# A change to a kernel

A Trainium2 kernel in Tile for eight cores. Each change is traced through the code before it is run; then its result is given, and at the end why.

## The inputs

From the reference program:

~~~python
kernel_name = 'mk_macaron_d1_jaxref_r8_faab82'
_drawn_inputs = setup_float32
def setup_float32(seed: int=0):
    np.random.seed(seed)
    _w = jnp.asarray
    def _L0_attn_setup():
        import jax, jax.numpy as jnp
        import numpy as np
        B, S, D = (2, 256, 256)
        H, HD = (16, 128)
        NEG_INF = -1e+30
        def _rope_tables(seq_len, head_dim):
            freqs = 1.0 / 10000.0 ** (np.arange(0, head_dim, 2, dtype=np.float32) / head_dim)
            pos = np.arange(seq_len, dtype=np.float32)
            ang = np.outer(pos, freqs)
            return (jnp.asarray(np.cos(ang)), jnp.asarray(np.sin(ang)))
        def _apply_rope(x, cos, sin):
            x1 = x[..., 0::2]
            x2 = x[..., 1::2]
            rx1 = x1 * cos - x2 * sin
            rx2 = x1 * sin + x2 * cos
            return jnp.stack([rx1, rx2], axis=-1).reshape(x.shape)
        key = jax.random.key(0)
        ks = jax.random.split(key, 5)
        scale = 1.0 / np.sqrt(D)
        return {'x': jax.random.normal(ks[0], (B, S, D), dtype=jnp.float32), 'Wq': jax.random.normal(ks[1], (D, H * HD), dtype=jnp.float32) * scale, 'Wk': jax.random.normal(ks[2], (D, H * HD), dtype=jnp.float32) * scale, 'Wv': jax.random.normal(ks[3], (D, H * HD), dtype=jnp.float32) * scale, 'Wo': jax.random.normal(ks[4], (H * HD, D), dtype=jnp.float32) * scale}
    _L0_attn_in = _L0_attn_setup()
    def _L0_ffn_setup():
        import jax, jax.numpy as jnp
        import numpy as np
        NUM_EXPERTS = 4
        key = jax.random.key(0)
        k1, k2, k3 = jax.random.split(key, 3)
        B, N, H = (8, 256, 256)
        E = NUM_EXPERTS
        I = H * 4 // E
        x = jax.random.normal(k1, (B, N, H), dtype=jnp.float32)
        gate_up_proj = jax.random.normal(k2, (E, H, 2 * I), dtype=jnp.float32) * 0.02
        down_proj = jax.random.normal(k3, (E, I, H), dtype=jnp.float32) * 0.02
        return {'x': x, 'gate_up_proj': gate_up_proj, 'down_proj': down_proj}
    _L0_ffn_in = _L0_ffn_setup()
    _d = {'L0_attn_x': _L0_attn_in['x'], 'L0_attn_Wq': _L0_attn_in['Wq'], 'L0_attn_Wk': _L0_attn_in['Wk'], 'L0_attn_Wv': _L0_attn_in['Wv'], 'L0_attn_Wo': _L0_attn_in['Wo'], 'L0_ffn_gate_up_proj': _L0_ffn_in['gate_up_proj'], 'L0_ffn_down_proj': _L0_ffn_in['down_proj']}
    _x0 = _d['L0_attn_x']
    _d['L0_attn_x'] = jax.random.normal(jax.random.fold_in(jax.random.key(0), 1), (4, 1024, 256), dtype=_x0.dtype)
    del _x0
    return _d
def setup_float32(seed=0):
    import zlib
    import numpy as np
    out = dict(_drawn_inputs(seed))
    spreads = {}
    factors = {'L0_ffn_gate_up_proj': 3.498, 'L0_ffn_down_proj': 3.497}
    for name, (base, spread) in spreads.items():
        noise = np.random.default_rng([zlib.crc32(name.encode()), seed]).standard_normal(out[name].shape)
        drawn = base * np.exp(spread * noise) if base else spread * noise
        out[name] = jnp.asarray(drawn.astype(out[name].dtype))
    for name, factor in factors.items():
        out[name] = (out[name] * factor).astype(out[name].dtype)
    return out
def setup_inputs():
    return {k: jnp.asarray(v).astype(jnp.bfloat16) for k, v in setup_float32(0).items()}
~~~

## The kernel

This version passes the check below.

~~~python
import contextlib
import numpy as np
import ml_dtypes
import concourse.bass as bass
from concourse import mybir
from concourse.replica_groups import get_cc_xor_peer_info
BF = mybir.dt.bfloat16
F32 = mybir.dt.float32
I32 = mybir.dt.int32
AF = mybir.ActivationFunctionType
OP = mybir.AluOpType
ET = mybir.EngineType
P = 128
S = 1024
D = 256
NH = 8
SCALE = 1.0 / np.sqrt(128.0)
EPS = 1e-5
GRAM = 2.0 ** -7
LIMIT = 78.0
def input_shard_spec():
    return {}
def _tables():
    freqs = 1.0 / 10000.0 ** (np.arange(0, P, 2, dtype=np.float32) / P)
    ang = np.outer(np.arange(S, dtype=np.float32), freqs)
    cos, sin = np.cos(ang).T, np.sin(ang).T
    c = np.repeat(cos, 2, axis=0)
    s = np.repeat(sin, 2, axis=0)
    s[0::2] *= -1.0
    return np.concatenate([c, s], axis=1).astype(ml_dtypes.bfloat16)
def _recompute(tc, ins, out, tab_d, id_d):
    nc = tc.nc
    x, wq, wk, wv, wo = (ins["L0_attn_" + n] for n in ("x", "Wq", "Wk", "Wv", "Wo"))
    gup, dnp = ins["L0_ffn_gate_up_proj"], ins["L0_ffn_down_proj"]
    with (
        tc.tile_pool(name="fc", bufs=1) as fc,
        tc.tile_pool(name="fw", bufs=2) as fw,
        tc.tile_pool(name="fs", bufs=2, space=bass.MemoryType.PSUM) as fs,
        tc.tile_pool(name="fm", bufs=2, space=bass.MemoryType.PSUM) as fm,
        tc.tile_pool(name="ft", bufs=2, space=bass.MemoryType.PSUM) as ft,
    ):
        def wide(shape):
            return fs.tile(shape, F32, name="fs", tag="fs")
        def mid(shape):
            return fm.tile(shape, F32, name="fm", tag="fm")
        ident = fc.tile([P, P], BF, name="f_ident")
        nc.gpsimd.dma_start(out=ident[:], in_=id_d[:, :])
        tab = fc.tile([P, 2, S], BF, name="f_tab")
        nc.gpsimd.dma_start(out=tab[:], in_=tab_d[:, :].rearrange("p (c s) -> p c s", c=2))
        gu = fc.tile([P, 4, 2, 512], BF, name="f_gu")
        dn = fc.tile([P, 4, 2, D], BF, name="f_dn")
        for e in range(4):
            nc.gpsimd.dma_start(out=gu[:, e], in_=gup[e, :, :].rearrange("(k p) f -> p k f", p=P))
            nc.gpsimd.dma_start(out=dn[:, e], in_=dnp[e, :, :].rearrange("(k p) f -> p k f", p=P))
        nhalf = fc.tile([P, 1], F32, name="f_nhalf")
        nc.gpsimd.memset(nhalf[:], -0.5)
        xs = fc.tile([P, 8, D], BF, name="f_xs")
        x1 = fc.tile([P, 8, D], F32, name="f_x1")
        ys = fc.tile([P, 8, D], BF, name="f_ys")
        h2T = fc.tile([P, 2, S], BF, name="f_h2T")
        qT = fc.tile([P, S], BF, name="f_qT")
        kT = fc.tile([P, S], BF, name="f_kT")
        v_sb = fc.tile([P, 8, P], BF, name="f_v")
        ctxT = fc.tile([P, S], BF, name="f_ctxT")
        mask = fc.tile([P, 8, S], BF, name="f_mask")
        nc.gpsimd.memset(mask[:], 0.0)
        for i in range(8):
            nc.gpsimd.affine_select(out=mask[:, i, :], in_=mask[:, i, :], pattern=[[-1, S]], compare_op=OP.is_ge, fill=-1e30, base=i * P, channel_multiplier=1)
        def norm_flip(src):
            st = fw.tile([P, 6], F32, name="f_st")
            mv = fw.tile([P, 2], F32, name="f_mv")
            nc.vector.bn_stats(out=st[:], in_=src)
            nc.vector.bn_aggr(out=mv[:], in_=st[:])
            rs = fw.tile([P, 1], F32, name="f_rs")
            nc.vector.tensor_scalar(out=rs[:], in0=mv[:, 1:2], scalar1=EPS, scalar2=None, op0=OP.add)
            nc.gpsimd.tensor_tensor(out=rs[:], in0=rs[:], in1=nhalf[:], op=OP.pow)
            h = fw.tile([P, D], BF, name="f_h")
            nc.vector.tensor_scalar(out=h[:], in0=src, scalar1=mv[:, 0:1], scalar2=rs[:], op0=OP.subtract, op1=OP.mult)
            ps = ft.tile([P, 2, P], BF, name="ft", tag="ft")
            for k in range(2):
                nc.tensor.transpose(out=ps[:, k, :], in_=h[:, k * P:(k + 1) * P], identity=ident[:])
            return ps
        def at(t, i):
            return t[:, bass.ds(i, 1), :].rearrange("p a d -> p (a d)")
        def ffn(src, dst):
            with tc.For_i(0, 4) as e:
                hT = fw.tile([P, 2, 256], BF, name="f_hT")
                for f in range(2):
                    nc.scalar.copy(out=hT[:, :, f * P:(f + 1) * P], in_=norm_flip(at(src, 2 * e + f))[:])
                g_ps = wide([P, 4, 256])
                for c in range(4):
                    for k in range(2):
                        nc.tensor.matmul(g_ps[:, c, :], lhsT=at(gu[:, :, k, c * P:(c + 1) * P], e), rhs=hT[:, k, :], start=(k == 0), stop=(k == 1))
                th = fw.tile([P, 2, 256], F32, name="f_th")
                nc.scalar.activation(th[:], g_ps[:, 0:2], AF.Tanh, scale=0.5)
                nc.vector.scalar_tensor_tensor(out=th[:], in0=th[:], scalar=1.0, in1=g_ps[:, 0:2], op0=OP.add, op1=OP.mult)
                it = fw.tile([P, 2, 256], BF, name="f_it")
                nc.vector.tensor_tensor(out=it[:], in0=g_ps[:, 2:4], in1=th[:], op=OP.mult)
                for f in range(2):
                    d_ps = mid([P, D])
                    for c in range(2):
                        nc.tensor.matmul(d_ps[:], lhsT=it[:, c, f * P:(f + 1) * P], rhs=at(dn[:, :, c, :], e), start=(c == 0), stop=(c == 1))
                    nc.vector.scalar_tensor_tensor(out=at(dst, 2 * e + f), in0=d_ps[:], scalar=0.25, in1=at(src, 2 * e + f), op0=OP.mult, op1=OP.add)
        with tc.For_i(0, 4) as b:
            xv = x[bass.ds(b, 1), :, :].rearrange("b (f p e) d -> e p (b f) d", f=2, e=4)
            ov = out[bass.ds(b, 1), :, :].rearrange("b (f p e) d -> e p (b f) d", f=2, e=4)
            for e in range(4):
                nc.gpsimd.dma_start(out=xs[:, 2 * e:2 * e + 2, :], in_=xv[e])
            ffn(xs, x1)
            hv = h2T[:].rearrange("p k (f q e) -> p k e f q", f=2, e=4)
            with tc.For_i(0, 4) as e:
                for f in range(2):
                    nc.vector.tensor_copy(out=hv[:, :, bass.ds(e, 1), f, :].rearrange("p k e q -> p k (e q)"), in_=norm_flip(at(x1, 2 * e + f))[:])
            with tc.For_i(0, 2048, P) as c0:
                wh = fw.tile([P, 3, 2, P], BF, name="f_wh")
                for n, w in enumerate((wq, wk, wv)):
                    nc.gpsimd.dma_start(out=wh[:, n], in_=w[:, bass.ds(c0, P)].rearrange("(k p) f -> p k f", p=P))
                woh = fw.tile([P, D], BF, name="f_woh")
                nc.gpsimd.dma_start(out=woh[:], in_=wo[bass.ds(c0, P), :])
                for n, dst in enumerate((qT, kT)):
                    qb = fw.tile([P, S], BF, name="f_qb")
                    for t in range(2):
                        ps = mid([P, 512])
                        for k in range(2):
                            nc.tensor.matmul(ps[:], lhsT=wh[:, n, k, :], rhs=h2T[:, k, t * 512:(t + 1) * 512], start=(k == 0), stop=(k == 1))
                        nc.scalar.copy(out=qb[:, t * 512:(t + 1) * 512], in_=ps[:])
                    qs = fw.tile([P, S], BF, name="f_qs")
                    a = qb[:].rearrange("(i two) f -> i two f", two=2)
                    s = qs[:].rearrange("(i two) f -> i two f", two=2)
                    nc.gpsimd.dma_start(out=s[:, 0], in_=a[:, 1])
                    nc.gpsimd.dma_start(out=s[:, 1], in_=a[:, 0])
                    nc.vector.tensor_tensor(out=qb[:], in0=qb[:], in1=tab[:, 0, :], op=OP.mult)
                    nc.vector.tensor_tensor(out=qs[:], in0=qs[:], in1=tab[:, 1, :], op=OP.mult)
                    nc.vector.tensor_tensor(out=dst[:], in0=qb[:], in1=qs[:], op=OP.add)
                for j in range(8):
                    ps = mid([P, P])
                    for k in range(2):
                        nc.tensor.matmul(ps[:], lhsT=h2T[:, k, j * P:(j + 1) * P], rhs=wh[:, 2, k, :], start=(k == 0), stop=(k == 1))
                    nc.scalar.copy(out=v_sb[:, j, :], in_=ps[:])
                with tc.For_i(0, 8) as i:
                    ps = wide([P, S])
                    for a in range(0, S, 512):
                        nc.tensor.matmul(ps[:, a:a + 512], lhsT=qT[:, bass.ds(i * P, P)], rhs=kT[:, a:a + 512], start=True, stop=True)
                    sc = fw.tile([P, S], F32, name="f_sc")
                    nc.vector.scalar_tensor_tensor(out=sc[:], in0=ps[:], scalar=float(SCALE), in1=at(mask, i), op0=OP.mult, op1=OP.add)
                    m = fw.tile([P, 1], F32, name="f_m")
                    nc.vector.reduce_max(out=m[:], in_=sc[:], axis=mybir.AxisListType.X)
                    nc.vector.tensor_scalar(out=m[:], in0=m[:], scalar1=-1.0, scalar2=None, op0=OP.mult)
                    pe = fw.tile([P, S], BF, name="f_pe")
                    l = fw.tile([P, 1], F32, name="f_l")
                    nc.scalar.activation(pe[:], sc[:], AF.Exp, bias=m[:], accum_out=l[:])
                    nc.vector.reciprocal(out=l[:], in_=l[:])
                    pT = fw.tile([P, 8, P], BF, name="f_pT")
                    for j in range(8):
                        tp = ft.tile([P, P], BF, name="ft", tag="ft")
                        nc.tensor.transpose(out=tp[:], in_=pe[:, j * P:(j + 1) * P], identity=ident[:])
                        nc.vector.tensor_copy(out=pT[:, j, :], in_=tp[:])
                    cps = mid([P, P])
                    for j in range(8):
                        nc.tensor.matmul(cps[:], lhsT=pT[:, j, :], rhs=v_sb[:, j, :], start=(j == 0), stop=(j == 7))
                    cx = fw.tile([P, P], BF, name="f_cx")
                    nc.vector.tensor_scalar(out=cx[:], in0=cps[:], scalar1=l[:], scalar2=None, op0=OP.mult)
                    tp = ft.tile([P, P], BF, name="ft", tag="ft")
                    nc.tensor.transpose(out=tp[:], in_=cx[:], identity=ident[:])
                    nc.scalar.copy(out=ctxT[:, bass.ds(i * P, P)], in_=tp[:])
                cv = ctxT[:].rearrange("p (f q e) -> p e f q", f=2, e=4)
                for e in range(4):
                    for f in range(2):
                        ps = mid([P, D])
                        nc.tensor.matmul(ps[:], lhsT=cv[:, e, f, :], rhs=woh[:], start=True, stop=True)
                        nc.vector.tensor_tensor(out=x1[:, 2 * e + f, :], in0=x1[:, 2 * e + f, :], in1=ps[:], op=OP.add)
            ffn(x1, ys)
            for e in range(4):
                nc.gpsimd.dma_start(out=ov[e], in_=ys[:, 2 * e:2 * e + 2, :])
def kernel(tc, ins, outs):
    nc = tc.nc
    out = outs[0]
    tab_d = nc.inline_tensor(_tables(), name="rope_tab")
    id_d = nc.inline_tensor(np.eye(P).astype(ml_dtypes.bfloat16), name="ident_tab")
    with tc.tile_pool(name="outer", bufs=1) as op_:
        flag = op_.tile([1, 1], I32, name="flag")
        _fast(tc, ins, out, tab_d, id_d, flag)
        bad = nc.values_load(flag[0:1, 0:1], min_val=0, max_val=1 << 17, skip_runtime_bounds_check_because="only compared with zero")
        with tc.If(bad > 0, preferred_fallthrough_block=False):
            _recompute(tc, ins, out, tab_d, id_d)
def _fast(tc, ins, out, tab_d, id_d, flag):
    nc = tc.nc
    x, wq, wk, wv, wo = (ins["L0_attn_" + n] for n in ("x", "Wq", "Wk", "Wv", "Wo"))
    gup, dnp = ins["L0_ffn_gate_up_proj"], ins["L0_ffn_down_proj"]
    with (
        tc.tile_pool(name="const", bufs=1) as cp,
        tc.tile_pool(name="work", bufs=2) as wp,
        tc.tile_pool(name="ptp", bufs=3) as ptp,
        tc.tile_pool(name="sps", bufs=2, space=bass.MemoryType.PSUM) as sp_,
        tc.tile_pool(name="mps", bufs=2, space=bass.MemoryType.PSUM) as mp_,
        tc.tile_pool(name="small", bufs=2, space=bass.MemoryType.PSUM) as smallp,
    ):
        def s_ps(shape, dtype=F32):
            return sp_.tile(shape, dtype, name="s", tag="s")
        def m_ps(shape, dtype=F32):
            return mp_.tile(shape, dtype, name="m", tag="m")
        def small(shape, dtype=F32):
            return smallp.tile(shape, dtype, name="small", tag="small")
        pid = nc.sync.partition_id()
        bidx = pid // 2
        par = pid % 2
        x_sb = cp.tile([P, 4, D], BF, name="x_sb")
        xb = x[bass.ds(bidx, 1), :, :].rearrange("b (k q e r) d -> e r q (b k) d", k=4, e=2, r=2)
        def xload(k0, k1):
            for e in range(2):
                nc.sync.dma_start(out=x_sb[e * 64:(e + 1) * 64, k0:k1, :], in_=xb[e, bass.ds(par, 1), :, k0:k1, :].rearrange("r q k d -> (r q) k d"))
        apid = nc.scalar.partition_id()
        apar = nc.scalar.snap(apid % 2)
        nc.scalar.dma_start(
            out=x_sb[64:128, 0:1, :],
            in_=x[bass.ds(apid // 2, 1), :, :].rearrange("b (k q e r) d -> e r q (b k) d", k=4, e=2, r=2)[1, bass.ds(apar, 1), :, 0:1, :].rearrange("r q k d -> (r q) k d"),
        )
        nc.sync.dma_start(out=x_sb[0:64, 0:1, :], in_=xb[0, bass.ds(par, 1), :, 0:1, :].rearrange("r q k d -> (r q) k d"))
        xload(1, 4)
        ident = cp.tile([P, P], BF, name="ident")
        nc.scalar.dma_start(out=ident[:], in_=id_d[:, :])
        gu2 = cp.tile([P, 2, 2, 512], BF, name="gu2")
        for e in range(2):
            nc.sync.dma_start(out=gu2[:, e], in_=gup[bass.ds(par + 2 * e, 1), :, :].rearrange("e (k p) f -> p (e k) f", p=P))
        dn2 = cp.tile([P, 2, 2, D], BF, name="dn2")
        for e in range(2):
            nc.sync.dma_start(out=dn2[:, e], in_=dnp[bass.ds(par + 2 * e, 1), :, :].rearrange("e (k p) f -> p (e k) f", p=P))
        wg = cp.tile([P, 2, 2, 256], BF, name="wg")
        for i, w in enumerate((wq, wk)):
            nc.sync.dma_start(out=wg[:, i], in_=w[:, bass.ds(pid * 256, 256)].rearrange("(k p) f -> p k f", p=P))
        wq_sb = cp.tile([P, 2, 1024], BF, name="wq_sb")
        wk_sb = cp.tile([P, 2, 1024], BF, name="wk_sb")
        wv_sb = cp.tile([P, 2, 1024], BF, name="wv_sb")
        for w_sb, w in ((wv_sb, wv), (wq_sb, wq), (wk_sb, wk)):
            nc.sync.dma_start(out=w_sb[:], in_=w[:, bass.ds(par * 1024, 1024)].rearrange("(k p) f -> p k f", p=P))
        tab = cp.tile([P, 2, S], BF, name="tab")
        nc.sync.dma_start(out=tab[:], in_=tab_d[:, :].rearrange("p (c s) -> p c s", c=2))
        wo_sb = cp.tile([P, NH, D], BF, name="wo_sb")
        vpar = nc.vector.partition_id() % 2
        v_own = nc.vector.snap(vpar)
        v_peer = nc.vector.snap(1 - vpar)
        early = cp.tile([P, 2], F32, name="early")
        nc.vector.memset(early[:, bass.ds(v_own, 1)], 0.0)
        nc.vector.memset(early[:, bass.ds(v_peer, 1)], 0.0)
        nhalf = cp.tile([P, 4], F32, name="nhalf")
        nc.gpsimd.memset(nhalf[:], -0.5)
        zero = cp.tile([P, 512], BF, name="zero")
        nc.vector.memset(zero[:], 0.0)
        warm = cp.tile([P, 4], F32, name="warm")
        nc.scalar.activation(warm[:], nhalf[:], AF.Silu)
        x1 = cp.tile([P, 4, D], F32, name="x1")
        hx = cp.tile([P, 4, D], BF, name="hx")
        hr = cp.tile([P, 4, D], BF, name="hr")
        h2T = [cp.tile([P, 2, 256], BF, name="h2T%d" % b) for b in range(4)]
        qT = cp.tile([P, NH, S], BF, name="qT")
        kT = cp.tile([P, NH, S], BF, name="kT")
        v_sb = cp.tile([P, 8, NH, 130], BF, name="v_sb")
        nc.gpsimd.memset(v_sb[:, :, :, 128:129], 1.0)
        ctxT = cp.tile([P, NH, S], BF, name="ctxT")
        rl = cp.tile([P, NH, 8], F32, name="rl")
        rbuf = cp.tile([P, 4, D], BF, name="rbuf")
        wsb = cp.tile([P, 4, D], BF, name="wsb")
        ybuf = cp.tile([P, 4, D], BF, name="ybuf")
        gbuf = cp.tile([P, 4, 8, D], BF, name="gbuf")
        nc.vector.memset(flag[:], 0)
        ones = cp.tile([P, P], BF, name="ones")
        peak = cp.tile([P, 8, 4], F32, name="peak")
        fscale = cp.tile([P, 1], F32, name="fscale")
        safe = cp.tile([P, 1], F32, name="safe")
        root32 = cp.tile([P, 4], F32, name="root32")
        nc.gpsimd.memset(root32[:], 1.0 / 32)
        tabg = cp.tile([P, 2, S], BF, name="tabg")
        nc.gpsimd.memset(ones[:], 1.0)
        def stats(src, n):
            st = wp.tile([P, n, 6], F32, name="st", tag="st%d" % n, bufs=4)
            mv = wp.tile([P, n, 2], F32, name="mv", tag="mv%d" % n, bufs=4)
            for k in range(n):
                nc.vector.bn_stats(out=st[:, k, :], in_=src[:, k, :])
            for k in range(n):
                nc.vector.bn_aggr(out=mv[:, k, :], in_=st[:, k, :])
            return mv
        def rstd(mv, n):
            rs = wp.tile([P, n], F32, name="rs", tag="rs%d" % n, bufs=4)
            nc.vector.tensor_scalar(out=rs[:], in0=mv[:, :, 1], scalar1=EPS, scalar2=None, op0=OP.add)
            nc.gpsimd.tensor_tensor(out=rs[:], in0=rs[:], in1=nhalf[:, :n], op=OP.pow)
            return [(mv[:, k, 0:1], rs[:, k:k + 1]) for k in range(n)]
        def apply(dst, src, ms, eng=nc.vector):
            eng.tensor_scalar(out=dst, in0=src, scalar1=ms[0], scalar2=ms[1], op0=OP.subtract, op1=OP.mult)
        def popcount(v):
            return bin(v).count("1")
        def peer(arm, xor):
            return get_cc_xor_peer_info(arm.logical, xor, node_id_4=arm.node_id_4)
        def send(cc, sem, arm, xor, dst, src):
            pi = peer(arm, xor)
            cc.remote_dma(dst, src, remote_sem=cc.sems[sem], pid=pi.peer_pid, routing_id=pi.peer_routing_id, dma_engine_mask=pi.peer_dma_mask)
        def swap(cc, sem, dst, src):
            for arm in tc.SwitchCoreId([ET.Pool], n=128):
                send(cc, sem, arm, 1, dst, src)
                cc.wait_inc(cc.sems[sem], popcount(peer(arm, 1).peer_dma_mask), acquire=[dst])
        def flip_in(h):
            ps = small([P, 2, P], BF)
            for k in range(2):
                nc.tensor.transpose(out=ps[:, k, :], in_=h[:, k * P:(k + 1) * P], identity=ident[:])
            return ps
        def ffn_up(hT):
            gu_ps = m_ps([P, 4, 2, 64])
            for c in range(4):
                for e in range(2):
                    for k in range(2):
                        nc.tensor.matmul(gu_ps[:, c, e, :], lhsT=gu2[:, e, k, c * P:(c + 1) * P], rhs=hT[:, k, e * 64:(e + 1) * 64], start=(k == 0), stop=(k == 1))
            return gu_ps
        def ffn_down(d_ps, it):
            for e in range(2):
                for c in range(2):
                    nc.tensor.matmul(d_ps[e * 64:(e + 1) * 64, :], lhsT=it[:, c, e, :], rhs=dn2[:, e, c, :], start=(c == 0), stop=(c == 1))
        def front(b, cc):
            src, dst = x_sb[:, b, :], x1[:, b, :]
            v = {}
            def ln_stats(o):
                v["st"] = wp.tile([P, 6], F32, name="st", tag="st", bufs=8)
                v["mv"] = wp.tile([P, 2], F32, name="mv", tag="mv", bufs=8)
                nc.vector.bn_stats(out=v["st"][:], in_=o)
                nc.vector.bn_aggr(out=v["mv"][:], in_=v["st"][:])
            def ln_eps():
                v["rs"] = wp.tile([P, 1], F32, name="rs", tag="rs", bufs=8)
                nc.vector.tensor_scalar(out=v["rs"][:], in0=v["mv"][:, 1:2], scalar1=EPS, scalar2=None, op0=OP.add)
            def ln_pow():
                nc.gpsimd.tensor_tensor(out=v["rs"][:], in0=v["rs"][:], in1=nhalf[:, :1], op=OP.pow)
            def ln_apply(o, eng=nc.vector):
                v["h"] = wp.tile([P, D], BF, name="h", tag="h", bufs=6)
                apply(v["h"][:], o, (v["mv"][:, 0:1], v["rs"][:]), eng)
            def t_flip():
                v["ps"] = flip_in(v["h"])
            def t_c():
                v["hT"] = wp.tile([P, 2, P], BF, name="hT", tag="hT", bufs=4)
                nc.scalar.copy(out=v["hT"][:], in_=v["ps"][:])
            def t_d():
                v["gu"] = ffn_up(v["hT"])
            def t_e():
                v["th"] = wp.tile([P, 2, 2, 64], F32, name="th1", tag="th1", bufs=4)
                nc.scalar.activation(v["th"][:], v["gu"][:, 0:2], AF.Silu)
            def t_f():
                v["it"] = wp.tile([P, 2, 2, 64], BF, name="it1", tag="it1", bufs=4)
                nc.vector.tensor_tensor(out=v["it"][:], in0=v["gu"][:, 2:4], in1=v["th"][:], op=OP.mult)
            def t_g():
                v["d"] = s_ps([P, D])
                ffn_down(v["d"], v["it"])
            def t_h():
                nc.vector.scalar_tensor_tensor(out=dst, in0=v["d"][:], scalar=0.5, in1=src, op0=OP.mult, op1=OP.add)
            def t_i():
                ln_stats(dst)
                ln_eps()
            def t_o():
                nc.scalar.copy(out=hx[:, b], in_=v["ps"][:].rearrange("p k q -> p (k q)"))
            def t_p():
                swap(cc, b, hr[:, b], hx[:, b])
            to = h2T[b][:].rearrange("p k (q e r) -> p r k e q", r=2, e=2)
            def t_q():
                nc.scalar.copy(out=to[:, bass.ds(apar, 1)].rearrange("p r k e q -> p (r k) e q"), in_=hx[:, b].rearrange("p (k e q) -> p k e q", k=2, e=2))
            def t_r():
                nc.vector.tensor_copy(out=to[:, bass.ds(v_peer, 1)].rearrange("p r k e q -> p (r k) e q"), in_=hr[:, b].rearrange("p (k e q) -> p k e q", k=2, e=2))
            return dict(
                S=lambda: (ln_stats(src), ln_eps()), R=ln_eps, P=ln_pow, a=lambda: ln_apply(src, nc.vector), b=t_flip, c=t_c, d=t_d, e=t_e, f=t_f, g=t_g,
                h=t_h, i=t_i, l=ln_pow, m=lambda: ln_apply(dst), n=t_flip, o=t_o, p=t_p, q=t_q, r=t_r,
            )
        def score_bound(cc):
            v = {}
            def gram(i):
                if i == 0:
                    v["g"] = small([P, 4, P])
                for h in range(2):
                    for k in range(2):
                        w = wg[:, i, k, h * P:(h + 1) * P]
                        nc.tensor.matmul(v["g"][:, 2 * i + h, :], lhsT=w, rhs=w, start=(k == 0), stop=(k == 1))
            def evac(n):
                v["a"] = wp.tile([P, 4, P], BF, name="gram", tag="gram", bufs=2)
                if n == 0:
                    nc.scalar.mul(out=v["a"][:], in_=v["g"][:], mul=GRAM)
                else:
                    nc.scalar.copy(out=v["a"][:], in_=v["g"][:])
            def square():
                v["g"] = small([P, 4, P])
                for n in range(4):
                    nc.tensor.matmul(v["g"][:, n, :], lhsT=v["a"][:, n, :], rhs=v["a"][:, n, :], start=True, stop=True)
            def square_elems():
                v["sq"] = wp.tile([P, 4, P], BF, name="gramsq", bufs=1)
                nc.scalar.activation(v["sq"][:], v["g"][:], AF.Square)
            def col_sums():
                v["c"] = small([P, 4])
                for n in range(4):
                    nc.tensor.matmul(v["c"][:, n:n + 1], lhsT=v["sq"][:, n, :], rhs=ones[:, 0:1], start=True, stop=True)
            def z0():
                v["cb"] = wp.tile([P, 4], BF, name="colsum", bufs=1)
                nc.vector.tensor_copy(out=v["cb"][:], in_=v["c"][:])
            def z1():
                v["t"] = small([P, 4])
                nc.tensor.matmul(v["t"][:], lhsT=ones[:], rhs=v["cb"][:], start=True, stop=True)
            def z2():
                v["r"] = wp.tile([P, 4], F32, name="root", bufs=1)
                nc.vector.tensor_scalar(out=v["r"][:], in0=v["t"][:], scalar1=2.0 ** -120, scalar2=None, op0=OP.max)
            def z3():
                nc.gpsimd.tensor_tensor(out=v["r"][:], in0=v["r"][:], in1=root32[:], op=OP.pow)
            def b0():
                cc.remote_dma_broadcast_einops(peak[:], v["r"][:], remote_sem=cc.sems[12], repeat="R p f -> S p R f")
            def c0():
                cc.wait_inc(cc.sems[12], 16, acquire=[peak[:]])
            def z4():
                mx = wp.tile([P, 2], F32, name="peakmax", bufs=1)
                nc.vector.tensor_reduce(out=mx[:], in_=peak[:].rearrange("p r (i h) -> p i r h", i=2), op=OP.max, axis=mybir.AxisListType.XY)
                nc.vector.tensor_tensor(out=safe[:], in0=mx[:, 0:1], in1=mx[:, 1:2], op=OP.mult)
                nc.vector.reciprocal(out=safe[:], in_=safe[:])
                nc.vector.tensor_scalar(out=safe[:], in0=safe[:], scalar1=float(LIMIT * GRAM / (1.04 * D * SCALE)), scalar2=1.0, op0=OP.mult, op1=OP.min)
                nc.vector.tensor_scalar(out=flag[:], in0=safe[0:1, :], scalar1=1.0, scalar2=None, op0=OP.is_lt)
                nc.vector.tensor_scalar(out=fscale[:], in0=safe[:], scalar1=float(SCALE), scalar2=None, op0=OP.mult)
            def t0():
                nc.vector.tensor_scalar(out=tabg[:], in0=tab[:], scalar1=safe[:], scalar2=None, op0=OP.mult)
            return dict(
                G0=lambda: gram(0), G1=lambda: gram(1), E0=lambda: evac(0), E1=lambda: evac(1), E2=lambda: evac(2), H0=square, H1=square, H2=square,
                U0=square_elems, Y0=col_sums, Z0=z0, Z1=z1, Z2=z2, Z3=z3, Z4=z4, B0=b0, C0=c0, T0=t0,
            )
        def proj_mm(h, t, i, qb, ev=True):
            w_sb = (wq_sb, wk_sb)[i]
            ps = m_ps([P, 512])
            for c in range(2):
                for k in range(2):
                    nc.tensor.matmul(ps[:, c * 256:(c + 1) * 256], lhsT=w_sb[:, k, h * P:(h + 1) * P], rhs=h2T[2 * t + c][:, k, :], start=(k == 0), stop=(k == 1))
            if ev:
                nc.scalar.copy(out=qb[:, i], in_=ps[:])
            return ps
        def qb_tile():
            return wp.tile([P, 2, 512], BF, name="qb", tag="qb", bufs=4)
        def rope_a(qb, t):
            qs = rope_swap(qb)
            return qs, rope_cos(qb, t)
        def rope_swap(qb):
            qs = wp.tile([P, 2, 512], BF, name="qs", tag="qs", bufs=4)
            a = qb[:].rearrange("(i two) c f -> i two c f", two=2)
            s = qs[:].rearrange("(i two) c f -> i two c f", two=2)
            nc.sync.dma_start(out=s[:, 0], in_=a[:, 1])
            nc.sync.dma_start(out=s[:, 1], in_=a[:, 0])
            return qs
        def rope_cos(qb, t, tab=tabg):
            cos = tab[:, 0:1, t * 512:(t + 1) * 512].broadcast_to([P, 2, 512])
            qc = wp.tile([P, 2, 512], BF, name="qc", tag="qc", bufs=3)
            nc.gpsimd.tensor_tensor(out=qc[:], in0=qb[:], in1=cos, op=OP.mult)
            return qc
        def rope_b(h, t, qs, qc, tab=tabg):
            sin = tab[:, 1:2, t * 512:(t + 1) * 512].broadcast_to([P, 2, 512])
            nc.vector.tensor_tensor(out=qs[:], in0=qs[:], in1=sin, op=OP.mult)
            for i, dst in enumerate((qT, kT)):
                nc.vector.tensor_tensor(out=dst[:, h, t * 512:(t + 1) * 512], in0=qc[:, i], in1=qs[:, i], op=OP.add)
        def proj_v(i, c, ev=True):
            ps = m_ps([P, 512])
            for k in range(2):
                nc.tensor.matmul(ps[:], lhsT=h2T[i // 2][:, k, (i % 2) * P:(i % 2 + 1) * P], rhs=wv_sb[:, k, c * 512:(c + 1) * 512], start=(k == 0), stop=(k == 1))
            if ev:
                v_evac(i, c, ps)
            return ps
        def v_evac(i, c, ps):
            eng = nc.scalar.copy if c else nc.vector.tensor_copy
            eng(out=v_sb[:, i, c * 4:c * 4 + 4, 0:128], in_=ps[:].rearrange("p (h d) -> p h d", d=P))
        mark = {}
        order = "A0 A1 A2 B0 A3 C0 A4 B1 A5 C1 A6 A7 B2 B3 C2 B4 B5 B6 B7 C3 C4 C5 C6 C7".split()
        items = [(int(o[1]), "AB".index(o[0])) for o in order if o[0] in "AB"]
        def raw(u):
            return (u.h, u.q0 // 512) in items[:4]
        class Unit:
            def __init__(self, h, q0, nt):
                self.h, self.q0, self.nt, self.t0 = h, q0, nt, q0 // P
                kt = list(range(self.t0 + nt))
                w = {j: min(nt, self.t0 + nt - j) * P for j in kt}
                groups, cur, tot = [], [], 0
                for j in kt:
                    if tot + w[j] > 1024:
                        groups.append(cur)
                        cur, tot = [], 0
                    cur.append(j)
                    tot += w[j]
                groups.append(cur)
                self.w, self.groups = w, groups[::-1]
                self.total = sum(w.values())
                self.off, self.col, self.pv, self.cx = 0, {}, None, None
            def start(self):
                self.pt = ptp.tile([P, 1920 + 128], BF, name="pt", tag="pt")
            def scores(self, g):
                h, pt, qe = self.h, self.pt, self.q0 + self.nt * P
                ps = s_ps([P, 1024])
                o, off = 0, self.off
                for j in self.groups[g]:
                    w = self.w[j]
                    mark["pe"] = nc.tensor.matmul(ps[:, o:o + w], lhsT=kT[:, h, j * P:(j + 1) * P], rhs=qT[:, h, qe - w:qe], start=True, stop=True).ins
                    self.col[j] = off + o + w - self.nt * P
                    o += w
                nc.scalar.activation(pt[:, off:off + o], ps[:, 0:o], AF.Exp, bias=-6.0, scale=fscale[:] if raw(self) else float(SCALE))
                dg = [j for j in self.groups[g] if j >= self.t0]
                for a in range(0, len(dg), 2):
                    j = dg[a]
                    step = self.w[j]
                    c0 = self.col[j] + (j - self.t0) * P
                    v = pt[:, c0:c0 + 2 * step].rearrange("p (a b) -> p a b", b=step)[:, :, 0:P]
                    nc.gpsimd.affine_select(out=v, in_=v, pattern=[[0, 2], [1, P]], compare_op=OP.is_ge, fill=0.0, base=0, channel_multiplier=-1)
                self.off += o
            def context(self, i):
                h = self.h
                i2, ii = divmod(i, 2)
                if i == 0:
                    self.cx = wp.tile([P, 4, P], BF, name="cx", tag="cx", bufs=3)
                if ii == 0:
                    self.pv = small([P, 2, 130])
                pv = self.pv
                js = list(range(self.t0 + i + 1))
                for n, j in enumerate(js):
                    c0 = self.col[j] + i * P
                    nc.tensor.matmul(pv[:, ii, 0:129], lhsT=self.pt[:, c0:c0 + P], rhs=v_sb[:, j, h, 0:129], start=(n == 0), stop=(n == len(js) - 1))
                if ii:
                    a = self.t0 + i2 * 2
                    r = rl[:, h, a:a + 2]
                    nc.vector.reciprocal(out=r, in_=pv[:, :, 128])
                    mark["dve"] = nc.vector.tensor_tensor(out=self.cx[:, i2 * 2:i2 * 2 + 2, :], in0=pv[:, :, 0:128], in1=r.unsqueeze(2).broadcast_to([P, 2, P]), op=OP.mult).ins
            def flip(self):
                tp = small([P, 4, P], BF)
                for i in range(self.nt):
                    nc.tensor.transpose(out=tp[:, i, :], in_=self.cx[:, i, :], identity=ident[:])
                nb = self.nt // 2
                nc.vector.tensor_copy(
                    out=ctxT[:, self.h, self.q0:self.q0 + self.nt * P].rearrange("p (b r e q) -> p b e r q", b=nb, r=2, e=2),
                    in_=tp[:, 0:self.nt].rearrange("p a f -> p (a f)").rearrange("p (b q e r) -> p b e r q", b=nb, r=2, e=2),
                )
        part = {}
        def wo_mm(b, h0, h1):
            po = m_ps([P, 2, D])
            for r in range(2):
                for h in range(h0, h1):
                    nc.tensor.matmul(po[:, r, :], lhsT=ctxT[:, h, b * 256 + r * P:b * 256 + (r + 1) * P], rhs=wo_sb[:, h, :], start=(h == h0), stop=(h == h1 - 1))
            own = po[:, bass.ds(v_own, 1), :].rearrange("p r d -> p (r d)")
            oth = po[:, bass.ds(v_peer, 1), :].rearrange("p r d -> p (r d)")
            if h1 < NH:
                po_o = wp.tile([P, D], F32, name="part_o", tag="part_o", bufs=1)
                po_p = wp.tile([P, D], F32, name="part_p", tag="part_p", bufs=1)
                nc.vector.tensor_copy(out=po_p[:], in_=oth)
                nc.vector.tensor_tensor(out=po_o[:], in0=own, in1=x1[:, b], op=OP.add)
                part[b] = (po_o, po_p)
                return
            ow = wp.tile([P, D], F32, name="ow", tag="ow", bufs=2)
            if b in part:
                po_o, po_p = part[b]
                nc.vector.tensor_tensor(out=wsb[:, b], in0=oth, in1=po_p[:], op=OP.add)
                nc.vector.tensor_tensor(out=ow[:], in0=own, in1=po_o[:], op=OP.add)
            else:
                nc.vector.tensor_copy(out=wsb[:, b], in_=oth)
                nc.vector.tensor_tensor(out=ow[:], in0=own, in1=x1[:, b], op=OP.add)
            part[b] = ow
        def post(b, cc):
            ow = part[b]
            swap(cc, 4 + b, rbuf[:, b], wsb[:, b])
            yield
            yield
            x2 = wp.tile([P, D], F32, name="x2", tag="x2", bufs=2)
            nc.vector.tensor_tensor(out=x2[:], in0=ow[:], in1=rbuf[:, b], op=OP.add)
            h3 = wp.tile([P, D], BF, name="h3", tag="h3", bufs=2)
            (ms,) = rstd(stats(x2[:].unsqueeze(1), 1), 1)
            yield
            if b < 2:
                yield
            apply(h3[:], x2[:], ms)
            yield
            ps = flip_in(h3)
            hT = wp.tile([P, 2, P], BF, name="hT3", tag="hT3", bufs=2)
            nc.scalar.copy(out=hT[:], in_=ps[:])
            yield
            gu_ps = ffn_up(hT)
            th = wp.tile([P, 2, 2, 64], F32, name="th", tag="th", bufs=2)
            nc.scalar.activation(th[:], gu_ps[:, 0:2], AF.Tanh, scale=0.5)
            nc.vector.scalar_tensor_tensor(out=th[:], in0=th[:], scalar=1.0, in1=gu_ps[:, 0:2], op0=OP.add, op1=OP.mult)
            it = wp.tile([P, 2, 2, 64], BF, name="it", tag="it", bufs=2)
            nc.vector.tensor_tensor(out=it[:], in0=gu_ps[:, 2:4], in1=th[:], op=OP.mult)
            yield
            d_ps = m_ps([P, D])
            ffn_down(d_ps, it)
            nc.vector.scalar_tensor_tensor(out=ybuf[:, b], in0=d_ps[:], scalar=0.25, in1=x2[:], op0=OP.mult, op1=OP.add)
            yield
            for arm in tc.SwitchCoreId([ET.Pool, ET.SP] + [ET.Activation] * (b == 3), n=128):
                me = arm.logical % 8
                send(cc, 8 + b, arm, me, gbuf[:, b, me, :], ybuf[:, b])
                if me == 0:
                    n = sum(popcount(get_cc_xor_peer_info(arm.logical ^ m, m, node_id_4=arm.node_id_4).peer_dma_mask) for m in range(8))
                    cc.wait_inc(cc.sems[8 + b], n, acquire=[gbuf[:, b]])
                    for e in range(2):
                        (nc.scalar if e and b == 3 else nc.sync).dma_start(
                            out=out[:, b * 256:(b + 1) * 256, :].rearrange("b (q e r) d -> e q b (r d)", e=2, r=2)[e],
                            in_=gbuf[e * 64:(e + 1) * 64, b].rearrange("q (b r) d -> q b (r d)", r=2),
                        )
            yield
        with tc.collective(replica_groups=[list(range(8))], shared_outs=[hr[:], rbuf[:], gbuf[:], peak[:]], sems=13) as cc:
            spec = dict(A=(0, 4), B=(512, 2), C=(768, 2))
            units = [Unit(int(o[1]), *spec[o[0]]) for o in order]
            use = [n for n, o in enumerate(order) if o[0] in "AB"]
            last = {k: max(n for n, o in enumerate(order) if o[0] == k) for k in "ABC"}
            pend = []
            state = dict(nproj=0)
            def project():
                n = state["nproj"]
                state["nproj"] += 1
                if n >= len(items):
                    return
                h, t = items[n]
                qb = qb_tile()
                yield
                for i in range(2):
                    proj_mm(h, t, i, qb)
                    yield
                pend.append((h, t, *rope_a(qb, t)))
            def rope_fin():
                if pend:
                    rope_b(*pend.pop(0))
            def run(g):
                for _ in g:
                    pass
            def v_tile(i):
                for c in range(2):
                    proj_v(i, c)
            seq = (
                "S0 P0 S1 a0 P1 S3 z z z z z b0 c0 a1 P3 S2 z z z z z d0 a3 b1 P2 e0 z b3 c1 f0 c3 z z z d1 a2 g0 e1 d3 f1 G0 h0 e3 b2 G1 i0 c2 g1 E0 f3 d2 l0 h1 H0 i1 "
                "e2 g3 E1 m0 l1 f2 z z n0 h3 H1 o0 m1 z g2 E2 i3 p0 n1 q0 h2 z H2 o1 l3 i2 q1 U0 p1 m3 r0 z z z z z z Y0 l2 n3 V01 Z0 o3 m2 q3 Z1 V00 p3 r1 W01 Z2 n2 "
                "W00 Z3 z J00 o2 q2 p2 z J01 K00 r3 B0 z J11 K01 z J10 D0 r2 M0 K11 z J21 K10 z J20 D1 K21 C0 z J30 K20 M1 Z4 J31 D2 K30 N0 V40 K31 D3 V41 W40 M2 N1 "
                "W41 V50 V51 W50 M3 W51 N2 V60 V61 W60 W61 N3 V70 V71 W70 W71 T0 V31 V30 W31 W30 V20 V21 W20 W21 V10 V11 W10 W11 "
            ).split()
            fr = [front(b, cc) for b in range(4)]
            bound = score_bound(cc)
            hold = {}
            def task(n):
                k, i = n[0], int(n[1]) if len(n) > 1 else 0
                if k == "z":
                    spin(1, 256)
                elif k == "V":
                    hold[n[1:]] = proj_v(i, int(n[2]), False)
                elif k == "W":
                    v_evac(i, int(n[2]), hold[n[1:]])
                elif k == "J":
                    hold["J" + n[1:]] = proj_mm(*items[i], int(n[2]), None, False)
                elif k == "K":
                    if "qb%d" % i not in hold:
                        hold["qb%d" % i] = qb_tile()
                    nc.scalar.copy(out=hold["qb%d" % i][:, int(n[2])], in_=hold["J" + n[1:]][:])
                elif k == "D":
                    hold["qs%d" % i] = rope_swap(hold["qb%d" % i])
                elif k == "M":
                    hold["qc%d" % i] = rope_cos(hold["qb%d" % i], items[i][1], tab if i < 4 else tabg)
                elif k == "N":
                    rope_b(*items[i], hold["qs%d" % i], hold["qc%d" % i], tab if i < 4 else tabg)
                elif k in "GEHUYZBCT":
                    bound[n]()
                else:
                    fr[i][k]()
            with tc.manual_schedule(engines={ET.PE, ET.Activation, ET.DVE, ET.Pool}):
                idle = s_ps([P, 1024])
                def spin(n, w):
                    for _ in range(n):
                        nc.tensor.matmul(idle[:, 0:w], lhsT=zero[:, 0:P], rhs=zero[:, 0:w], start=True, stop=True)
                spin(14, 512)
                for n in seq:
                    task(n)
            state["nproj"] = 4
            LEAD = 5
            vq = []
            posts = []
            def tick():
                with contextlib.ExitStack() as es:
                    for i in mark.values():
                        es.enter_context(tc.issue_after(i))
                    for p in list(posts):
                        try:
                            next(p)
                        except StopIteration:
                            posts.remove(p)
            prev = pprev = None
            for n, u in enumerate(units):
                if n == 4:
                    nc.sync.dma_start(out=wo_sb[:], in_=wo[bass.ds(par * 1024, 1024), :].rearrange("(h p) f -> p h f", p=P))
                pj = project() if state["nproj"] < len(use) and use[state["nproj"]] <= n + LEAD else iter(())
                next(pj, None)
                u.start()
                nctx = prev.nt if prev else 0
                per = max(1, nctx // 2)
                for g in range(2):
                    u.scores(g)
                    if g == 0 and pprev:
                        pprev.flip()
                    for i in range(g * per, min(nctx, (g + 1) * per)):
                        prev.context(i)
                        if i == g * per and g == 0:
                            rope_fin()
                    if g == 0 and not prev:
                        rope_fin()
                    next(pj, None)
                    if n >= 1 and vq:
                        proj_v(*vq.pop(0))
                    tick()
                next(pj, None)
                pprev, prev = prev, u
                if n == last['A'] + 2:
                    for b in range(2):
                        wo_mm(b, 0, NH)
                        posts.append(post(b, cc))
                if n == last['B'] + 2:
                    wo_mm(2, 0, NH)
                    posts.append(post(2, cc))
                if n == 23:
                    wo_mm(3, 0, 6)
            pprev.flip()
            for g in range(2):
                prev.context(g)
            prev.flip()
            while posts:
                tick()
            wo_mm(3, 6, NH)
            last = post(3, cc)
            next(last)
            idle2 = s_ps([P, 512])
            for _ in range(12):
                nc.tensor.matmul(idle2[:], lhsT=zero[:, 0:P], rhs=zero[:], start=True, stop=True)
            for _ in last:
                pass
~~~

## The check

Each version is built for the chip and then run in the instruction-level simulator with its race detector on. The run must end, and the outputs must be finite and agree with the reference within bounds. A version can fail by a data race, a semaphore race, a deadlock, NaN or inf, wrong values, a read of memory that it has not written, or a refusal by the build. The simulator fills memory that was never written with NaN and refuses most reads of bytes that still belong to an earlier tile. Tile gives a tile its slot at its first write; tiles of one tag take their slots in the order in which the code first writes them, while other ready work may be reordered; a deadlock over slots is found when the kernel is built. The race detector takes semaphore waits and drains, with what follows from them, as order. Queue order serves between TensorE's matmuls and transposes, except in the row-tile case below; on another engine it does not order a compute instruction's write after an earlier compute instruction's read, whatever the distance. It also counts as data races, when nothing orders them, two engines on one PSUM bank and 32-partition quadrant, reads included; two matmuls from different row tiles of one tiling mode into one bank and quadrant; and two Pool instructions in which different Q7 cores both read or both write the same 16 partitions, the cores being counted from each operand's start partition. A wait on an engine's compute instruction covers its earlier compute instructions. Most reads of SBUF or PSUM bytes last written under another tensor's name are refused, padding included.

## Change 1, to the kernel above

~~~diff
--- before.py
+++ after.py
@@ -463,7 +463,7 @@
         order = "A0 A1 A2 B0 A3 C0 A4 B1 A5 C1 A6 A7 B2 B3 C2 B4 B5 B6 B7 C3 C4 C5 C6 C7".split()
         items = [(int(o[1]), "AB".index(o[0])) for o in order if o[0] in "AB"]
         def raw(u):
-            return (u.h, u.q0 // 512) in items[:4]
+            return (u.h, u.q0 // 512) in items[:1]
         class Unit:
             def __init__(self, h, q0, nt):
                 self.h, self.q0, self.nt, self.t0 = h, q0, nt, q0 // P
@@ -620,10 +620,10 @@
                 for c in range(2):
                     proj_v(i, c)
             seq = (
-                "S0 P0 S1 a0 P1 S3 z z z z z b0 c0 a1 P3 S2 z z z z z d0 a3 b1 P2 e0 z b3 c1 f0 c3 z z z d1 a2 g0 e1 d3 f1 G0 h0 e3 b2 G1 i0 c2 g1 E0 f3 d2 l0 h1 H0 i1 "
-                "e2 g3 E1 m0 l1 f2 z z n0 h3 H1 o0 m1 z g2 E2 i3 p0 n1 q0 h2 z H2 o1 l3 i2 q1 U0 p1 m3 r0 z z z z z z Y0 l2 n3 V01 Z0 o3 m2 q3 Z1 V00 p3 r1 W01 Z2 n2 "
-                "W00 Z3 z J00 o2 q2 p2 z J01 K00 r3 B0 z J11 K01 z J10 D0 r2 M0 K11 z J21 K10 z J20 D1 K21 C0 z J30 K20 M1 Z4 J31 D2 K30 N0 V40 K31 D3 V41 W40 M2 N1 "
-                "W41 V50 V51 W50 M3 W51 N2 V60 V61 W60 W61 N3 V70 V71 W70 W71 T0 V31 V30 W31 W30 V20 V21 W20 W21 V10 V11 W10 W11 "
+                "S0 P0 S1 a0 P1 S2 z z z z z b0 c0 a1 P2 S3 z z z z z d0 a2 b1 P3 e0 z b2 c1 f0 c2 z z z d1 a3 g0 e1 d2 f1 G0 h0 e2 b3 G1 i0 c3 g1 E0 f2 d3 l0 h1 H0 i1 "
+                "e3 g2 E1 m0 l1 f3 z z n0 h2 H1 o0 m1 z g3 q0 i2 p0 E2 n1 h3 o1 l2 z z z H2 i3 q1 p1 U0 m2 r0 z z z z z z n2 l3 Y0 o2 V11 Z0 q2 m3 p2 Z1 V10 r1 W11 Z2 "
+                "n3 Z3 W10 z J00 o3 B0 q3 r2 z J01 K00 p3 z J11 K01 z J10 D0 M0 K11 r3 z J21 K10 z J20 D1 K21 C0 z J30 K20 Z4 T0 J31 D2 K30 N0 M1 V40 K31 D3 V41 W40 "
+                "W41 M3 V50 N1 V51 W51 W50 M2 V61 N3 V60 W61 V71 W60 N2 W71 V70 V00 W70 W00 V01 V21 W01 W21 V20 V30 W20 W30 V31 W31 "
             ).split()
             fr = [front(b, cc) for b in range(4)]
             bound = score_bound(cc)
@@ -645,9 +645,9 @@
                 elif k == "D":
                     hold["qs%d" % i] = rope_swap(hold["qb%d" % i])
                 elif k == "M":
-                    hold["qc%d" % i] = rope_cos(hold["qb%d" % i], items[i][1], tab if i < 4 else tabg)
+                    hold["qc%d" % i] = rope_cos(hold["qb%d" % i], items[i][1], tab if i < 1 else tabg)
                 elif k == "N":
-                    rope_b(*items[i], hold["qs%d" % i], hold["qc%d" % i], tab if i < 4 else tabg)
+                    rope_b(*items[i], hold["qs%d" % i], hold["qc%d" % i], tab if i < 1 else tabg)
                 elif k in "GEHUYZBCT":
                     bound[n]()
                 else:
~~~

### Trace

1. The diff by hunk.
   - `raw(u)`: `items[:4]` becomes `items[:1]`, so only unit A0 takes `scale=fscale[:]`.
   - `seq`: fronts 2 and 3 trade places early on. `p2` goes before `p3`, `B0` before `p3`, and `T0` directly after `Z4`. The V/W tile order, `M`/`N` order and spin places change. Tags touched include `small` and `m` (2 slots of one bank each), `s` (2 slots of two banks), `h`, `gram`, `qc`, `qb`, `qs`; semaphores 2, 3 and 12.
   - `M` and `N`: `tab if i < 1 else tabg`, so items 1 to 3 read `tabg`.

2. Is the scale still consistent? `items` begins (0,0), (1,0), (2,0), (0,1). Item 0 is rotated with plain `tab`, and A0, with q and k both from item 0, uses `fscale = safe*SCALE`. A1 and A2 now have q and k both times `safe` and the immediate `SCALE`. B0 and C0 of head 0 take q from item 3 (times `safe`), k columns 0 to 511 plain and the rest times `safe`. With `safe` = 1 (`op1=OP.min` against 1.0) all of these are equal. With `safe` < 1, `is_lt` sets `flag` and `_recompute` rewrites the output; meanwhile every score carries `safe` at least once, so the exponent stays within the same bound. Mixed heads already exist in B1, where k of item 1 was plain. Both branches give the right numbers.

3. Who writes `tabg` before it is read? `T0` is `nc.vector.tensor_scalar(out=tabg[:], in0=tab[:], scalar1=safe[:]...)`. In the new order: `C0 z J30 K20 Z4 T0 J31 D2 K30 N0 M1`. The first reader is `M1` on Pool, after `T0` in trace order, so Tile records the dependency. `N1`, `N3`, `N2` come later still. `M0` and `N0` read `tab`, loaded by DMA. `safe` and `fscale` come from `Z4`, before `T0`. This closes.

4. Are the front chains in order, since each lambda reads what an earlier one put in `v`?
   - b=2: S2 P2 a2 b2 c2 d2 e2 f2 g2 h2 i2 l2 m2 n2 o2 q2 p2 r2, in that order across the lines.
   - b=3: S3 P3 a3 b3 c3 d3 e3 f3 g3 h3 i3 l3 m3 n3 o3 q3 p3 r3.
   - b=0 and b=1 also hold; `q0` now precedes `p0`, but both only read `hx`.
   - Bound: G0 G1 E0 H0 E1 H1 E2 H2 U0 Y0 Z0 Z1 Z2 Z3 B0 C0 Z4 T0, each after its producer. `E2` precedes `H2`, so `v["a"]` is the third one.

5. Tag `small`, two slots. First writes: b0 b1 b2 G0 b3 H0 n0 H1 n1 H2 n2 Y0 Z1 n3. For each, the reader that releases the tile two before it is already issued:
   - b2 after c0; G0 after c1; b3 after c2; H0 after E0 (the reader of G0's tile); n0 after c3.
   - H1 after E1; n1 after o0; H2 after E2; n2 after o1; Y0 after U0; Z1 after o2; n3 after Z0.

   In `H1 o0 m1 z g3 q0 i2 p0 E2 n1`, `o0` is ahead of `n1`; in `n2 l3 Y0 o2 V11 Z0 ... Z1`, both `o2` and `Z0` are ahead of `Z1`. No PE write waits for a later instruction.

6. Tag `m`, two slots. First writes: d0 d1 d2 d3 V11 V10 J00 J01 J11 J10 J21 J20 J30 J31 V40 V41 V50 V51 V61 V60 V71 V70 V00 V01 V21 V20 V30 V31.
   - First trips: d2 needs e0 and f0, present; d3 needs e1 and f1, present.
   - Middle: V11 needs f2, V10 needs f3; J00 needs W11, J01 needs W10; J11 needs K00; J10 needs K01; J21 needs K11; J20 needs K10; J30 needs K21; J31 needs K20; V40 needs K30; V41 needs K31.
   - End: V50 W40, V51 W41, V61 W50, V60 W51, V71 W61, V70 W60, V00 W71, V01 W70, V21 W00, V20 W01, V30 W21, V31 W20.

   Every reader stands earlier in `seq`. All sixteen V and sixteen W tokens occur once, so `v_sb` is filled for i = 0..7 and c = 0, 1.

7. Tag `s`: `idle` holds one slot until the last `z`. g0 h0, g1 h1, g2 h2, g3 h3 share the other: g1 follows h0, g2 follows h1 (end of line one), and `g3` follows `h2` in line two. This closes.

8. SBUF tags.
   - `h`, 6 slots and 8 tiles: m2 needs b0, m3 needs b1; both done.
   - `gram`, 2 slots: E2 needs H0; done.
   - `qc`, 3 slots, first writes M0 M1 M3 M2: the fourth needs `N0`, which stands before `M1`.
   - `qb` and `qs` have 4 tiles in 4 slots. `D0` to `D3` each follow both K tokens of their item (`J31 D2` follows K21 and K20; `K31 D3` follows K30).

9. Does `h2T` exist for its readers? V11 and V10 read `h2T[0]`; q0 and r0 precede. J00 reads `h2T[0]` and `h2T[1]`; q1 and r1 precede. J30 (t=1) reads `h2T[2]` and `h2T[3]`; q2, r2, q3 and r3 precede. V40..V71 come after.

10. Could Pool hang across cores, now that `p3` lies between `B0` and `C0`? Pool order is p0 l2 p1 l3 p2 Z3 B0 p3 M0 C0. A swap on semaphore b waits only for the peer's send of the same b, which on every core comes before that core's own wait. `C0` waits for 16 on `cc.sems[12]`, and every core issues `B0` before blocking at `p3`. Semaphores 3 and 12 are distinct, so neither wait can be met by the other's increments. `hr` is sliced per b and `peak` is separate, so no remote write lands on another's bytes. Inside one core every dependency points backward in `seq`, so no cycle arises.

11. PSUM sharing: each V, J and small tile has a bank to itself, with one reading engine per V tile (`nc.scalar.copy if c else nc.vector.tensor_copy`). The Trainium skill states that two engines on one bank and quadrant collide; Tile's waits on slot release keep the next PE write behind the evacuation. The two column tiles of `ffn_down` are untouched. `M1`..`M3` on Pool read `tabg` together with DVE reads, and these reads need no order.

12. Weighing: no fault was met. The riskiest new access is the read of `tabg` by `M1` soon after its production; `Z4 T0 J31 D2 K30 N0 M1` closes it. Next is the `p3` wait ahead of `C0`, closed by `B0` preceding it on all cores. The printed lines do not show how the collective helpers lower, a small remainder of doubt. The forecast is that the version should pass.

Verdict before the run: it passes the check (chance of passing: 90 in 100).

### Result

The version passed the check.

## Why change 1 passed

A near version read memory that it had not written, or went out of bounds:

~~~text
concourse.bass_interp.WorkerFailure: Worker process crashed during simulation: 1 (exit code 1), 2 (exit code 1), 3 (exit code 1), 4 (exit code 1), 6 (exit code 1), 7 (exit code 1), 8 (exit code 1)
Worker 1 raised RuntimeError: Attempt to read data for sbuf tensor tabg_180 (id: 42) accessed memory that's uninitialized
(The other workers' errors are in this exception's `raised`, and on stderr.)
~~~

From that version to this one:

~~~diff
--- before.py
+++ after.py
@@ -621,8 +621,8 @@
                     proj_v(i, c)
             seq = (
-                "S0 P0 S1 a0 P1 S3 z z z z z b0 c0 a1 P3 S2 z z z z z d0 a3 b1 P2 e0 z b3 c1 f0 c3 z z z d1 a2 g0 e1 d3 f1 G0 h0 e3 b2 G1 i0 c2 g1 E0 f3 d2 l0 h1 H0 i1 "
-                "e2 g3 E1 m0 l1 f2 z z n0 h3 H1 o0 m1 z g2 E2 i3 p0 n1 q0 h2 z H2 o1 l3 i2 q1 U0 p1 m3 r0 z z z z z z Y0 l2 n3 V01 Z0 o3 m2 q3 Z1 V00 p3 r1 W01 Z2 n2 "
-                "W00 Z3 z J00 o2 q2 p2 z J01 K00 r3 B0 z J11 K01 z J10 D0 r2 M0 K11 z J21 K10 z J20 D1 K21 C0 z J30 K20 M1 Z4 T0 J31 D2 K30 N0 V40 K31 D3 V41 W40 M2 N1 "
-                "W41 V50 V51 W50 M3 W51 N2 V60 V61 W60 W61 N3 V70 V71 W70 W71 V31 V30 W31 W30 V20 V21 W20 W21 V10 V11 W10 W11 "
+                "S0 P0 S1 a0 P1 S2 z z z z z b0 c0 a1 P2 S3 z z z z z d0 a2 b1 P3 e0 z b2 c1 f0 c2 z z z d1 a3 g0 e1 d2 f1 G0 h0 e2 b3 G1 i0 c3 g1 E0 f2 d3 l0 h1 H0 i1 "
+                "e3 g2 E1 m0 l1 f3 z z n0 h2 H1 o0 m1 z g3 q0 i2 p0 E2 n1 h3 o1 l2 z z z H2 i3 q1 p1 U0 m2 r0 z z z z z z n2 l3 Y0 o2 V11 Z0 q2 m3 p2 Z1 V10 r1 W11 Z2 "
+                "n3 Z3 W10 z J00 o3 B0 q3 r2 z J01 K00 p3 z J11 K01 z J10 D0 M0 K11 r3 z J21 K10 z J20 D1 K21 C0 z J30 K20 Z4 T0 J31 D2 K30 N0 M1 V40 K31 D3 V41 W40 "
+                "W41 M3 V50 N1 V51 W51 W50 M2 V61 N3 V60 W61 V71 W60 N2 W71 V70 V00 W70 W00 V01 V21 W01 W21 V20 V30 W20 W30 V31 W31 "
             ).split()
             fr = [front(b, cc) for b in range(4)]
~~~

The change makes items 1 to 3 read `tabg`: `M` and `N` now pass `tab if i < 1 else tabg`. In the kernel before, items 0 to 3 all used the loaded `tab`, so `M1` could stand ahead of `Z4` and `T0` could come after the last `N`. Now `t0`, the only writer of `tabg` (`out=tabg[:], in0=tab[:]`), must be issued before the first reader. The new string does this: `C0 z J30 K20 Z4 T0 J31 D2 K30 N0 M1`. `M1` (Pool, cosine half) follows `T0`, and `N1`, `N3`, `N2` come later, so Tile sees a write before each read and orders them.

The near version's string has `C0 z J30 K20 M1 Z4 T0`, with `M1` two tokens ahead of `T0`. Dependencies follow the order in which the code issues accesses, so nothing made that read wait, and the message names it: "sbuf tensor tabg_180 ... uninitialized". The reader is `M1`'s `rope_cos`: it is the only token before `T0` there that takes `tabg`, and every reader after `T0` waits for its write. The rule comes from the code and the message.

`raw` was narrowed to `items[:1]` to match, so A0 alone takes `fscale`.

The trace in hindsight. Step 3 decided it: it names `T0` as writer and `M1` as first reader, and the near version fails on exactly that pair's order.

Step 10 is false in "every core issues `B0` before blocking at `p3`", and step 12 repeats it with "the `p3` wait ahead of `C0`, closed by `B0` preceding it". `wait_inc` there only declares a count; no engine is held at `p3`, and later accesses of `hr[:, b]` wait, first `r3`. The same step's "A swap on semaphore b waits" and "`C0` waits for 16" are false in the same way: both only declare a count, and for semaphore 12 it is `Z4`'s read of `peak` that waits for the 16. The absence of a cycle stands without that order.

The slot lists of steps 5 to 8 recount correctly. The pass settles the doubt about how the collective helpers lower, for this simulator only; the race-free result on a chip is not run.

To carry over. When a hand-scheduled kernel switches a consumer from a loaded table to one computed later, check that the computing task stands before the first such consumer in the issue order, and that every matching scale factor was switched for the same items.
